# A change to a kernel

A Trainium2 kernel in Tile for eight cores. Each change is traced through the code before it is run; then its result is given, and at the end why.

## The inputs

From the reference program:

~~~python
kernel_name = 'mk_conv_preact_d2_conv_nhwc192_68cd6d'
~~~

The reference program's inputs, by name, type and shape, before any split over the cores:

~~~text
x: bfloat16 [8, 96, 96, 192]
L0_conv_W_in: bfloat16 [192, 384]
L0_conv_b_in: bfloat16 [384]
L0_conv_conv_w: bfloat16 [384, 1, 3, 3]
L0_conv_ln_g: bfloat16 [384]
L0_conv_ln_b: bfloat16 [384]
L0_conv_W_out: bfloat16 [384, 192]
L0_conv_b_out: bfloat16 [192]
L1_conv_dw_kernel: bfloat16 [7, 7, 1, 192]
L1_conv_dw_bias: bfloat16 [192]
L1_conv_ln_gamma: bfloat16 [192]
L1_conv_ln_beta: bfloat16 [192]
L1_conv_w0: bfloat16 [192, 768]
L1_conv_b0: bfloat16 [768]
L1_conv_w1: bfloat16 [768, 192]
L1_conv_b1: bfloat16 [192]
L1_conv_gamma: bfloat16 [192]
~~~

## The kernel

This version passes the check below. Parts that the changes do not touch are left out, as marked.

~~~python
import math
from concourse import mybir, masks
from concourse.libnrt import ArmIdentity
from concourse.kernels.custom_comms.operand import get_peer_info
AL = mybir.AluOpType
AF = mybir.ActivationFunctionType
BF = mybir.dt.bfloat16
F32 = mybir.dt.float32
I32 = mybir.dt.int32
AX = mybir.AxisListType
H = 96
C = 192
C2 = 384
NB = 12
NB7 = 24
DEC = 0.6
NT = 5
ORDERED = {mybir.EngineType.PE, mybir.EngineType.Activation, mybir.EngineType.DVE, mybir.EngineType.Pool}
RB = 14
TPH = [5, 5, 5, 5, 4]
def input_shard_spec():
    return {"x": (("core_a", "core_b", "hbm"), None, None, None)}
def compute(tc, nc, ins, emit, late=None):
    pe, dve, act, pool, sp = nc.tensor, nc.vector, nc.scalar, nc.gpsimd, nc.sync
# ... lines 25 to 29 left out
    ):
        xh = bp.tile([128, 96, C], BF, name="xh", offset=0)
        xw = bp.tile([128, 96, C], BF, name="xw", offset=37248)
        z = [bp.tile([97, 98, 98], BF, name=f"z{i}", offset=74496 + 19232 * i) for i in range(2)]
        for a, b in ((0, 5), (5, 20), (20, 45), (45, 70), (70, 96)):
            sp.dma_start(out=xh[:96, a:b], in_=x[:, a:b, :])
        Win = bp.tile([96, 2, C2], BF, name="Win", offset=131648)
        sp.dma_start(out=Win[:], in_=ins["L0_conv_W_in"][:, :].rearrange("(h p) d -> p h d", h=2))
        bin_ = bp.tile([97, C2], BF, name="bin_", offset=133184)
        sp.dma_start(out=bin_[96:97, :], in_=ins["L0_conv_b_in"][:].unsqueeze(0))
        kraw = bp.tile([128, NB, 9], BF, name="kraw", offset=136224)
        for g in range(4):
            sp.dma_start(out=kraw[32 * g:32 * g + 32], in_=ins["L0_conv_conv_w"][:, 0, :, :].rearrange("(b c) u v -> c b (u v)", c=32))
        brow = bp.tile([96, C], BF, name="brow", offset=136448)
        sp.dma_start(out=brow[:], in_=x[95])
        di = bp.tile([96, 98], I32, name="di", offset=129984)
        df = bp.tile([96, 98], F32, name="df", offset=130400)
        ee = bp.tile([96, 98], F32, name="ee", offset=130816)
        eq = bp.tile([96, 98], F32, name="eq", offset=131232)
        MW = cp.tile([128, 98], BF, name="MW")
        MH = cp.tile([128, 99], BF, name="MH")
# ... lines 51 to 62 left out
        ident = cp.tile([128, 128], BF, name="ident")
        masks.make_identity(nc, ident[:])
        identf = cp.tile([128, 128], F32, name="identf")
        dve.tensor_copy(identf[:], ident[:])
        ri = cp.tile([128, 48], I32, name="ri")
        rf = cp.tile([128, 48], F32, name="rf")
        Et = cp.tile([128, 48], F32, name="Et")
        Eb = cp.tile([128, 48], F32, name="Eb")
# ... lines 71 to 75 left out
        mask32 = cp.tile([128, 32], F32, name="mask32")
        dve.tensor_reduce(mask32[:], ident[:].rearrange("p (g c) -> p c g", c=32), AX.X, AL.add)
        mask8 = cp.tile([128, 8], F32, name="mask8")
        dve.tensor_reduce(mask8[:], ident[:].rearrange("p (g c) -> p c g", c=8), AX.X, AL.add)
        A8 = cp.tile([128, 16, 8], F32, name="A8")
        dve.tensor_copy(A8[:], mask8[:].unsqueeze(1).broadcast_to((128, 16, 8)))
        A8b = cp.tile([8, 128], BF, name="A8b")
        dve.tensor_copy(A8b[:].rearrange("p (s c) -> p s c", c=8), A8[0:8])
        bo4 = cp.tile([128, 32], BF, name="bo4")
# ... lines 85 to 87 left out
        G6 = cp.tile([96, 16, 6], F32, name="G6")
# ... lines 89 to 91 left out
        ones = cp.tile([128, 128], BF, name="ones")
        dve.memset(ones[:], 1.0)
        mhalf = cp.tile([128, 16], F32, name="mhalf")
        pool.memset(mhalf[:], -0.5)
        def rsqrt_eps(out, var, eps, n):
            pool.tensor_scalar(var, var, 0.0, eps, AL.max, AL.add)
            pool.tensor_tensor(out, var, mhalf[:out.shape[0], :n], AL.pow)
        def newton(y, v, tmp):
            yi = y.bitcast(I32)
            dve.tensor_single_scalar(yi, v.bitcast(I32), 1, AL.logical_shift_right)
            dve.tensor_scalar(yi, yi, -1, 0x5F3759DF, AL.mult, AL.add)
            for _ in range(2):
                dve.tensor_tensor(tmp, y, y, AL.mult)
                dve.scalar_tensor_tensor(tmp, tmp, -0.5, v, AL.mult, AL.mult)
                dve.scalar_tensor_tensor(y, tmp, 1.5, y, AL.add, AL.mult)
        kp3 = cp.tile([128, NB, 4, 4], BF, name="kp3")
# ... lines 108 to 115 left out
        xTb = bp.tile([97, 2, 4, 98], BF, name="xTb", offset=133952)
        Pb = bp.tile([128, NB, 4, 49], BF, name="Pb", offset=112960)
# ... lines 118 to 120 left out
        corrE = [bp.tile([128, 48, 48], BF, name=f"corrE{i}", offset=118464 + 4608 * i) for i in range(2)]
# ... lines 122 to 125 left out
        W1 = bp.tile([128, NB, 2, 2, 2, 2, 32], BF, name="W1", offset=148416)
# ... lines 127 to 135 left out
        Wp = bp.tile([97, 2, C2], BF, name="Wp", offset=146496)
        bo_full = cp.tile([128, C], BF, name="bo_full")
        b1_full = cp.tile([128, C], BF, name="b1_full")
        dwb = cp.tile([128, NB7], F32, name="dwb")
        b0p = cp.tile([128, 6], F32, name="b0p")
        D4 = bp.tile([128, NB7, 180], BF, name="D4", offset=136896)
        kpad = bp.tile([96, 2, 225], BF, name="kpad", offset=145536)
        q4 = cp.tile([128, NB, 4, 48], BF, name="q4")
        KPS = NB7 * 225 + 64
        kscr = nc.dram_tensor("kscr", [8 * KPS], BF)
        dsc = cp.tile([128, 4], F32, name="dsc")
        d1, d2 = -0.1 * DEC, -0.1 * DEC * DEC
        for f in range(4):
            for g in range(4):
                far = (g < 2, g >= 2, g % 2 == 0, g % 2 == 1)[f]
                dve.memset(dsc[32 * g:32 * g + 32, f:f + 1], d2 if far else d1)
        with (
            tc.psum_pool(name="gram", bufs=1) as gp,
            tc.psum_pool(name="zps", bufs=4) as zp,
            tc.psum_pool(name="border", bufs=3) as pp,
            tc.manual_schedule(engines=ORDERED),
        ):
            def ps():
                return pp.tile([128, 512], F32, name="b")
            g_ = gp.tile([96, 2, 96], F32, name="g")
            ssum = bp.tile([96, 2, 96], F32, name="ssum", offset=137632)
            ind = bp.tile([96, 98], BF, name="ind", offset=136896)
            zrow = bp.tile([98, 98], BF, name="zrow", offset=137216)
            dve.memset(ind[:], 1.0)
            dve.memset(ind[:, 0:98:97], 0.0)
            for w0_ in range(0, 96, 5):
                n = min(5, 96 - w0_)
                for hf in range(2):
                    zt = zp.tile([98, 5, 99], F32, name="zt")
                    for k in range(n):
                        w = w0_ + k
                        kr = 128 if w < 20 else 96
                        xs = xh[:kr, w, 96 * hf:96 * hf + 96]
                        pe.matmul(zt[:96, k, :], xs, MH[:kr], start=True, stop=True)
                        pe.matmul(g_[:, hf, :], xs, xs,
                                  start=w == 0 and hf == 0, stop=w == 95 and hf == 1, skip_group_check=True)
                    o = z[hf][:96, :, 1 + w0_:1 + w0_ + n]
                    i_ = zt[:96, :n, :98].rearrange("c w h -> c h w")
                    if hf == 0:
                        act.activation(o, i_, AF.Copy)
                    else:
                        dve.tensor_copy(o, i_)
                    dve.tensor_copy(ssum[:, hf, w0_:w0_ + n], zt[:96, :n, 98])
                if w0_ == 10:
                    t_ = ps()
                    pe.matmul(t_[:98, :98], MH[:96, :98], ind[:], start=True, stop=False)
                    pe.matmul(t_[:98, :98], ind[:], MW[:96], start=False, stop=True)
                    act.activation(zrow[:], t_[:98, :98], AF.Copy)
                    sp.dma_start(out=z[1][96:97, :, :], in_=zrow[:])
                    for k in range(4):
                        a, b = 24 * k, 24 * (k + 1)
                        sp.dma_start(out=xw[:96, a:b], in_=x[a:b].rearrange("h w c -> w h c"))
                    Wc = cp.tile([128, NB, C], BF, name="Wc")
                    gl = cp.tile([128, NB], BF, name="gl")
                    for g in range(4):
                        sp.dma_start(out=Wc[32 * g:32 * g + 32], in_=ins["L0_conv_W_out"][:, :].rearrange("(b c) d -> c b d", c=32))
                        sp.dma_start(out=gl[32 * g:32 * g + 32], in_=ins["L0_conv_ln_g"][:].rearrange("(b c) -> c b", c=32))
                    Wo = bp.tile([128, 3, C], BF, name="Wo", offset=127680)
                    sp.dma_start(out=Wo[:], in_=ins["L0_conv_W_out"][:, :].rearrange("(b c) d -> c b d", c=128))
                    lnb = cp.tile([128, 3], BF, name="lnb")
                    sp.dma_start(out=lnb[:], in_=ins["L0_conv_ln_b"][:].rearrange("(b c) -> c b", c=128))
                    rows = cp.tile([1, 4, C], BF, name="rows")
                    sp.dma_start(out=rows[:, 0], in_=ins["L0_conv_b_out"][:].unsqueeze(0))
                    sp.dma_start(out=rows[:, 1], in_=ins["L1_conv_gamma"][:].unsqueeze(0))
                    sp.dma_start(out=rows[:, 2], in_=ins["L1_conv_b1"][:].unsqueeze(0))
                    k49 = bp.tile([49, C], BF, name="k49", offset=129600)
                    sp.dma_start(out=k49[:], in_=ins["L1_conv_dw_kernel"][:, :, :, :].rearrange("a b o c -> (a b o) c"))
                    dwb8 = cp.tile([8, NB7], BF, name="dwb8")
                    sp.dma_start(out=dwb8[:], in_=ins["L1_conv_dw_bias"][:].rearrange("(c b) -> c b", c=8))
                    w0 = cp.tile([96, 2, 768], BF, name="w0")
                    sp.dma_start(out=w0[:], in_=ins["L1_conv_w0"][:, :].rearrange("(h p) d -> p h d", h=2))
                    lg1 = cp.tile([96, 2], BF, name="lg1")
                    sp.dma_start(out=lg1[:], in_=ins["L1_conv_ln_gamma"][:].rearrange("(h p) -> p h", h=2))
                    lb1 = cp.tile([96, 2], BF, name="lb1")
                    sp.dma_start(out=lb1[:], in_=ins["L1_conv_ln_beta"][:].rearrange("(h p) -> p h", h=2))
                    b0 = cp.tile([128, 6], BF, name="b0")
                    sp.dma_start(out=b0[:], in_=ins["L1_conv_b0"][:].rearrange("(m p) -> p m", p=128))
                    w1 = cp.tile([128, 6, C], BF, name="w1")
                    sp.dma_start(out=w1[:], in_=ins["L1_conv_w1"][:, :].rearrange("(m p) d -> p m d", p=128))
            def wpass(h0, alt=False):
                n = min(5, 96 - h0)
                for hf in range(2):
                    zt = zp.tile([98, 5, 99], F32, name="zt")
                    o = z[hf][:96, 1 + h0:1 + h0 + n, :]
                    for k in range(n):
                        pe.matmul(zt[:96, k, :98], xw[:, h0 + k, 96 * hf:96 * hf + 96], MW[:], start=k == 0 or not (hf or alt), stop=not (hf or alt), skip_group_check=True)
                    if hf or alt:
                        pe.matmul(zt[:96, :n, :98], ident[:96, :96], o, start=False, stop=True, skip_group_check=True)
                    if hf or alt:
                        act.activation(o, zt[:96, :n, :98], AF.Copy)
                    else:
                        dve.tensor_tensor(o, zt[:96, :n, :98], o, AL.add)
            st1 = cp.tile([96, 2, 2], F32, name="st1")
            junk = bp.tile([97, 97], F32, name="junk", offset=135520)
            dve.tensor_reduce(st1[:, :, 0], ssum[:], AX.X, AL.add)
            for hf in range(2):
                dve.scalar_tensor_tensor(junk[:96, :96], g_[:, hf, :], 1.0, identf[:96, :96], AL.mult, AL.mult, accum_out=st1[:, hf, 1:2])
            wq = list(range(0, 96, 5))
            def fill(n=1, alt=False):
                for _ in range(min(n, len(wq))):
                    wpass(wq.pop(0), alt)
            fill(3)
            gsb = ps()
            pe.matmul(gsb[:96, :4], G6[:].rearrange("p a b -> p (a b)"), st1[:].rearrange("p a b -> p (a b)"), start=True, stop=True)
            gs = gsb[:96, :4].rearrange("p (a b) -> p a b", a=2)
            mu1 = cp.tile([96, 2], F32, name="mu1")
            v1 = cp.tile([96, 2], F32, name="v1")
            mu2_ = cp.tile([96, 2], F32, name="mu2_")
            r1 = cp.tile([96, 2], F32, name="r1")
            tb1 = cp.tile([96, 2], BF, name="tb1")
# ... lines 251 to 253 left out
            dve.scalar_tensor_tensor(v1[:], gs[:, :, 1], inv, v1[:], AL.mult, AL.subtract)
            dve.tensor_scalar(v1[:], v1[:], 0.0, 1e-5, AL.max, AL.add)
            newton(r1[:], v1[:], mu2_[:])
            dve.scalar_tensor_tensor(tb1[:], mu1[:], -1.0, r1[:], AL.mult, AL.mult)
            for hf in range(2):
                dve.tensor_scalar(Wp[:96, hf, :], Win[:, hf, :], r1[:, hf:hf + 1], None, AL.mult)
            for f in range(4):
                src = (xw[:96, 0, :], brow[:], xh[:96, 0, :], xh[:96, 95, :])[f]
                t_ = ps()
                for hf in range(2):
                    pe.matmul(t_[:96, 96 * hf:96 * hf + 96], src[:, 96 * hf:96 * hf + 96], ident[:96, :96], start=True, stop=True)
                act.activation(xTb[:96, :, f, 1:97], t_[:96, :192].rearrange("p (a b) -> p a b", a=2), AF.Copy)
                fill(1, f < 3)
            bpv = ps()
            for hf in range(2):
                pe.matmul(bpv[96:97, :C2], tb1[:, hf:hf + 1], Win[:, hf, :], start=hf == 0, stop=hf == 1)
            dve.tensor_tensor(Wp[96:97, 1, :], bpv[96:97, :C2], bin_[96:97, :], AL.add)
            fill()
            grp = [(2, 3), (0, 1), (1, 3), (0, 2)]
            n_ev = 0
            for f in range(4):
                for u in range(2):
                    g = grp[f][u]
                    t_ = ps()
                    tv = t_[:, :147].rearrange("p (k s) -> p k s", k=3)
                    for k3 in range(3):
                        for hf in range(2):
                            k = 96 + hf
                            pe.matmul(tv[:, k3, :], Wp[:k, hf, 128 * k3:128 * k3 + 128], xTb[:k, hf, f, u:u + 97:2],
                                      start=hf == 0, stop=hf == 1)
                    for k4 in range(4):
# ... lines 285 to 292 left out
            for b0_ in range(0, NB, 6):
                for f in range(4):
                    t_ = ps()
                    tv = t_[:, :288].rearrange("p (k s) -> p k s", k=6)
                    for kb in range(6):
                        for v in range(2):
# ... lines 299 to 304 left out
                            else:
                                for g in range(4):
                                    pe.matmul(tv[32 * g:32 * g + 32, kb, :], W1[:, b0_ + kb, a, b, g // 2, f - 2], rhs,
                                              start=v == 0, stop=v == 1, tile_position=(0, 32 * g), skip_group_check=True)
                    if f % 2:
                        dve.tensor_scalar(q4[:, b0_:b0_ + 6, f, :], tv, dsc[:, f:f + 1], None, AL.mult)
                    else:
                        act.activation(q4[:, b0_:b0_ + 6, f, :], tv, AF.Copy, scale=dsc[:, f:f + 1])
                    fill()
            fill(99)
        moff = [0, 11520, 23040, 34560, 46080]
        mixed = [bp.tile([128, NB, 2, TPH[t], 48], BF, name=f"mixed{t}", offset=moff[t]) for t in range(NT)]
        W4off = [[118464 + 6144 * b for b in range(3)], [0, 6144, 12288], [18432, 24576, 30720]]
        W4 = [[bp.tile([128, NB7, 128], BF, name=f"W4_{a}{b}", offset=W4off[a][b]) for b in range(3)] for a in range(3)]
        def build_W4(eng, a, k0=0, k1=24):
            for k in range(k0, k1):
                b, c = k // 8, k % 8
                o = W4[a][b][:].rearrange("p k (i j c) -> p k i j c", i=4, j=4)[:, :, :, :, c]
                i_ = D4[:].rearrange("p k (x y) -> p k x y", x=12)[:, :, 4 * a:4 * a + 4, 4 * b:4 * b + 4]
                if eng is act:
                    act.activation(o, i_, AF.Copy, scale=mask8[:, c:c + 1])
                else:
                    eng.tensor_scalar(o, i_, mask8[:, c:c + 1], None, AL.mult)
        bc_pool = tc.psum_pool(name="bps", bufs=5)
        pp = bc_pool.__enter__()
        with tc.psum_pool(name="acc", bufs=1) as ap_:
            S1 = ap_.tile([128, 480], F32, name="S1")
            S2 = ap_.tile([128, 480], F32, name="S2")
            SZ = ap_.tile([64, 480], F32, name="SZ")
            def ps():
                return pp.tile([128, 512], F32, name="b")
            def prep0():
                pool.memset(kpad[:], 0.0)
                for hf in range(2):
                    t_ = ps()
                    pe.matmul(t_[:96, :49], k49[:, 96 * hf:96 * hf + 96], ident[:49, :49], start=True, stop=True)
                    act.activation(kpad[:, hf].rearrange("p (x y) -> p x y", x=15)[:, 4:11, 4:11], t_[:96, :49].rearrange("p (x y) -> p x y", x=7), AF.Copy)
                for hf in range(2):
                    sp.dma_start(out=kscr[:].rearrange("(c e) -> c e", c=8)[4 * hf:4 * hf + 4, :NB7 * 225].rearrange("c (b e) -> c b e", b=NB7), in_=kpad[:, hf])
                zt64 = cp.tile([8, 64], BF, name="zt64")
                dve.memset(zt64[:], 0.0)
                sp.dma_start(out=kscr[:].rearrange("(c e) -> c e", c=8)[:, NB7 * 225:], in_=zt64[:])
                for pi in range(4):
                    for pj in range(4):
                        s_ = kscr[:].rearrange("(c e) -> c e", c=8)[:, 15 * pi + pj:15 * pi + pj + NB7 * 225].rearrange("c (b e) -> c b e", b=NB7)[:, :, :180]
                        p0 = (pi * 4 + pj) * 8
                        sp.dma_start(out=D4[p0:p0 + 8], in_=s_)
            def prep1():
                t_ = ps()
                lnbb = bp.tile([128, 3, 128], BF, name="lnbb", offset=128832)
                dve.tensor_copy(lnbb[:], lnb[:].unsqueeze(2).broadcast_to((128, 3, 128)))
                for m in range(3):
                    pe.matmul(t_[:, :C], lnbb[:, m], Wo[:, m], start=m == 0, stop=False)
                pe.matmul(t_[:, :C], ones[:1, :], rows[:, 0], start=False, stop=True)
                dve.tensor_copy(bo_full[:], t_[:, :C])
                dve.tensor_tensor(rows[:, 3], rows[:, 1], rows[:, 2], AL.mult)
                t_ = ps()
                pe.matmul(t_[:, :2 * C], ones[:1, :], rows[:, 1:4:2].rearrange("p a c -> p (a c)") if False else rows[:, 1:3].rearrange("p a c -> p (a c)"), start=True, stop=True)
                gfull = cp.tile([128, C], BF, name="gfull")
                dve.tensor_copy(gfull[:], t_[:, :C])
                dve.tensor_tensor(w1[:], w1[:], gfull[:].unsqueeze(1).broadcast_to((128, 6, C)), AL.mult)
                t_ = ps()
                pe.matmul(t_[:, :C], ones[:1, :], rows[:, 3], start=True, stop=True)
                dve.tensor_copy(b1_full[:].rearrange("p (b c) -> p c b", c=8), t_[:, :C].rearrange("p (c b) -> p c b", c=8))
                t_ = ps()
                pe.matmul(t_[:, :NB7], A8b[:], dwb8[:], start=True, stop=True)
                dve.tensor_copy(dwb[:], t_[:, :NB7])
                t_ = ps()
                for m in range(6):
                    for hf in range(2):
                        pe.matmul(t_[:, m:m + 1], w0[:, hf, 128 * m:128 * m + 128], lb1[:, hf:hf + 1], start=hf == 0, stop=hf == 1)
                dve.tensor_tensor(b0p[:], t_[:, :6], b0[:], AL.add)
                lg1f = cp.tile([96, 2], F32, name="lg1f")
                dve.tensor_single_scalar(lg1f[:], lg1[:], math.sqrt(C), AL.mult)
                for hf in range(2):
                    dve.tensor_scalar(w0[:, hf], w0[:, hf], lg1f[:, hf:hf + 1], None, AL.mult)
            def prep2():
                for k in range(0, NB, 3):
                    dve.tensor_tensor(Wc[:, k:k + 3], Wc[:, k:k + 3], gl[:, k:k + 3].unsqueeze(2).broadcast_to((128, 3, C)), AL.mult)
            def prep3():
                t_ = ps()
                for kb in range(NB):
                    pe.matmul(t_[:, :C], ones[:], Wc[:, kb], start=kb == 0, stop=kb == NB - 1)
                cm = cp.tile([128, C], F32, name="cm")
                dve.tensor_single_scalar(cm[:], t_[:, :C], 1.0 / (4 * C2), AL.mult)
                for k in range(0, NB, 3):
                    dve.tensor_tensor(Wc[:, k:k + 3], Wc[:, k:k + 3], cm[:].unsqueeze(1).broadcast_to((128, 3, C)), AL.subtract)
            corrs = [bp.tile([128, 48, 48], BF, name=f"corr{i}", offset=64960 + 4608 * i) for i in range(2)]
            def corr_of(kb):
                return (corrE if kb < 2 else corrs)[kb % 2]
            def load_xp(t):
                nph = TPH[t]
                M = nph * 24
                if t in (2, 3):
                    xp = bp.tile([120, 16, C], BF, name="xp", offset=145536, bufs=2)
                else:
                    xp = sm.tile([120, 16, C], BF, name="ost", bufs=2)
                for ph in range(nph):
                    h0 = 4 * (5 * t + ph)
                    sp.dma_start(
                        out=xp[24 * ph:24 * ph + 24].rearrange("p (d e) c -> p d (e c)", d=4),
                        in_=x[h0:h0 + 4].rearrange("d (w e) c -> w d (e c)", e=4),
                    )
                (dve if t < 3 else pool).tensor_tensor(xp[:M], xp[:M], bo_full[:M].unsqueeze(1).broadcast_to((M, 16, C)), AL.add)
                xps[t] = xp
            xps = {}
            def do_corr(kb):
                co = corr_of(kb)
                R = RB
                bc = lambda ap, n, ax: ap
                def outer(o, e, e0, n1, q, q0, n2, eng=pool):
                    eng.tensor_tensor(o, e[:, e0:e0 + n1].unsqueeze(2).broadcast_to((128, n1, n2)),
                                       q[:, q0:q0 + n2].unsqueeze(1).broadcast_to((128, n1, n2)), AL.mult)
                def outer2(o, q, q0, n1, e, e0, n2):
                    pool.tensor_tensor(o, q[:, q0:q0 + n1].unsqueeze(2).broadcast_to((128, n1, n2)),
                                       e[:, e0:e0 + n2].unsqueeze(1).broadcast_to((128, n1, n2)), AL.mult)
                qt, qb, ql, qr = (q4[:, kb, f] for f in range(4))
                outer(co[:, 0:R, :], Et, 0, R, qt, 0, 48, dve if kb > 1 else pool)
                outer(co[:, 48 - R:48, :], Eb, 48 - R, R, qb, 0, 48)
                outer2(co[:, R:48 - R, 0:R], ql, R, 48 - 2 * R, Et, 0, R)
                outer2(co[:, R:48 - R, 48 - R:48], qr, R, 48 - 2 * R, Eb, 48 - R, R)
                tmp = sm.tile([128, 4, RB, RB], BF, name="ctmp")
                for k, (r0, s0, q, e) in enumerate([(0, 0, ql, Et), (0, 48 - R, qr, Eb), (48 - R, 0, ql, Et), (48 - R, 48 - R, qr, Eb)]):
                    outer2(tmp[:, k], q, r0, R, e, s0, R)
                    pool.tensor_tensor(co[:, r0:r0 + R, s0:s0 + R], co[:, r0:r0 + R, s0:s0 + R], tmp[:, k], AL.add)
            def do_proj(kb):
                Pq = bp.tile([128, 49, 49], BF, name="Pq", offset=55296, bufs=2)
                for r0 in range(0, 49, 10):
                    n = min(10, 49 - r0)
                    t_ = ps()
                    for hf in range(2):
                        k = 96 + hf
                        for g in range(4):
                            pi, pj = g // 2, g % 2
                            pe.matmul(t_[32 * g:32 * g + 32, :n * 49], Wp[:k, hf, 32 * kb:32 * kb + 32],
                                      z[hf][:k, 2 * r0 + pi:2 * r0 + pi + 2 * n - 1:2, pj:pj + 97:2],
                                      start=hf == 0, stop=hf == 1, tile_position=(0, 32 * g))
                    act.activation(Pq[:, r0:r0 + n, :], t_[:, :n * 49].rearrange("p (r s) -> p r s", s=49), AF.Copy)
                return Pq
            def do_conv(kb, Pq):
                co = corr_of(kb)
                sqs = []
                for t in range(NT):
                    nph = TPH[t]
                    t_ = ps()
                    N = nph * 48
# ... lines 451 to 459 left out
                    sq = sm.tile([128, 480], BF, name="sq", bufs=6)
# ... lines 461 to 463 left out
            def do_stats(kb, sqs):
                def one(S, qd, src):
                    pe.matmul(S[32 * qd:32 * qd + 32, :src.shape[1]], bo4[:], src, start=kb == 0, stop=kb == NB - 1,
                              tile_position=(0, 32 * qd), skip_group_check=True)
                mf = [mixed[t][:, kb].rearrange("p i r s -> p (i r s)") for t in range(NT)]
                for t in range(4):
                    one(S1, t, mf[t])
                one(SZ, 0, mf[4])
                for t in range(4):
                    one(S2, t, sqs[t][:])
                one(SZ, 1, sqs[4][:, :384])
# ... lines 475 to 494 left out
            m_ = bp.tile([128, 480], F32, name="lnm", offset=76416)
            v_ = bp.tile([128, 480], F32, name="lnv", offset=78336)
            act.activation(m_[:], S1[:], AF.Square, scale=1.0 / C2)
            dve.scalar_tensor_tensor(v_[:], S2[:], 1.0 / C2, m_[:], AL.mult, AL.subtract)
            m4 = bp.tile([32, 384], F32, name="lnm4", offset=81792)
            v4 = bp.tile([32, 384], F32, name="lnv4", offset=83328)
            act.activation(m4[:], SZ[0:32, :384], AF.Square, scale=1.0 / C2)
            dve.scalar_tensor_tensor(v4[:], SZ[32:64, :384], 1.0 / C2, m4[:], AL.mult, AL.subtract)
        x1 = [bp.tile([120, NB7, 16, 8], BF, name=f"x1_{t}", offset=55296 + 6144 * t) for t in range(NT)]
        xhp = bp.tile([128, NB7, 26, 26], BF, name="xhp", offset=86016)
        rT = cp.tile([120, NT, 4, 4], F32, name="rT")
        gst = cp.tile([128, 4, NT], F32, name="gst")
        S4 = cp.tile([128, 4, 2], F32, name="S4")
        mu2 = cp.tile([128, 4], F32, name="mu2")
        v2 = cp.tile([128, 4], F32, name="v2")
        r2 = cp.tile([128, 4], F32, name="r2")
        t2 = cp.tile([128, 4], F32, name="t2")
        n2 = cp.tile([128, 4], F32, name="n2")
        def to_patches(t, j, t_, on_dve, gram):
            nph = TPH[t]
            M = nph * 24
# ... lines 516 to 531 left out
        ):
            cyc = [0]
            def ps():
                k = cyc[0] % 6
                cyc[0] += 1
                return pp.tile([128, 512], F32, name="b") if k < 5 else p2.tile([128, 512], F32, name="b2")
            def pt2():
                return tp.tile([128, 512], F32, name="tp")
            def wout(t, i, j, banks, o=0):
                M = TPH[t] * 24
                for kb in range(NB):
                    for g in range(4):
                        mf = mixed[t][32 * g:32 * g + 32, kb, i].rearrange("p r s -> p (r s)")
                        pe.matmul(banks[g][:M, o:o + C], mf[:, j:j + 2 * M - 1:2],
                                  Wc[32 * g:32 * g + 32, kb, :], start=kb == 0, stop=kb == NB - 1,
                                  tile_position=(32 * g, 0))
            def resid(t, i, j, banks, o=0):
                M = TPH[t] * 24
                for g in range(4):
                    po, pj = 1 - g // 2, 1 - g % 2
                    pos = (2 * i + po) * 4 + 2 * j + pj
                    dve.scalar_tensor_tensor(
                        x1[t][:M, :, pos, :].rearrange("p b c -> p c b"),
                        banks[g][:M, o:o + C].rearrange("p (c b) -> p c b", c=8),
                        rT[:M, t, i * 2 + j, g:g + 1],
                        xps[t][:M, pos, :].rearrange("p (c b) -> p c b", c=8), AL.mult, AL.add)
# ... lines 558 to 560 left out
            gram_ = gpool.tile([128, 512], F32, name="gram")
            gram = gram_[:].rearrange("p (j m) -> p j m", j=4)
            tbk = [ps(), ps(), gram_, pt2()]
            def rt_t(t):
                src, base = (v_, 32 * (t % 4)) if t < 4 else (v4, 0)
                nph = TPH[t]
                M = nph * 24
                for i in range(2):
                    for j in range(2):
                        o = 16 * (t // 4) + (i * 2 + j) * 4
                        s0 = i * nph * 48 + j
                        pe.matmul(tbk[t % 4][:M, o:o + 4], src[base:base + 4, s0:s0 + 2 * M - 1:2],
                                  identf[base:base + 4, base:base + 4], start=True, stop=True)
            def rt_e(t):
                M = TPH[t] * 24
                o = 16 * (t // 4)
                dve.tensor_scalar(rT[:M, t].rearrange("p a g -> p (a g)"), tbk[t % 4][:M, o:o + 16], 0.0, 1e-5, AL.max, AL.add)
            def rt_s(a, b, M):
                act.activation(rT[:M, a:b], rT[:M, a:b], AF.Sqrt)
                dve.reciprocal(rT[:M, a:b], rT[:M, a:b])
# ... lines 581 to 588 left out
            warm = cp.tile([1, 1], F32, name="warm")
# ... lines 590 to 619 left out
            junk2 = sm.tile([128, 128], BF, name="jk", bufs=2)
# ... lines 621 to 633 left out
        with (
            tc.psum_pool(name="dconv", bufs=2) as pc,
            tc.psum_pool(name="dtb", bufs=1) as pt,
            tc.psum_pool(name="dmisc", bufs=3) as pm,
            tc.manual_schedule(engines=ORDERED),
        ):
            yc = bp.tile([128, NB7, 120], BF, name="yc", offset=49152)
            yb = bp.tile([120, 16, C], BF, name="yb", offset=148416)
            def conv(t, b0_, b1_):
                nph = TPH[t]
                M = nph * 24
                for b4 in range(b0_, b1_):
                    cps = pc.tile([128, 512], F32, name="cps")
                    cv = cps[:, :480].rearrange("p (k m) -> p k m", k=4)
                    for k in range(4):
                        blk = 4 * b4 + k
                        for a in range(3):
                            for b in range(3):
                                pe.matmul(cv[:, k, :M], W4[a][b][:, blk, :],
                                          xhp[:, blk, 5 * t + a:5 * t + a + nph, b:b + 24],
                                          start=a + b == 0, stop=a + b == 4)
                    dve.tensor_tensor(yc[:, 4 * b4:4 * b4 + 4, :M], cv[:, :, :M],
                                      dwb[:, 4 * b4:4 * b4 + 4].unsqueeze(2).broadcast_to((128, 4, M)), AL.add)
            todo = []
            rate = [4]
            flipped = [0]
            scaled = [0]
            def pump(n):
                for _ in range(n):
                    if not todo or flipped[0] < todo[0][0]:
                        return
                    todo.pop(0)[1]()
            def back(t):
                M = TPH[t] * 24
                tb = pt.tile([128, NB7, 16, 8], BF, name="tb")
                for blk in range(NB7):
                    pe.transpose(tb[:M, blk].rearrange("p s c -> p (s c)"), yc[:, blk, :M], ident[:])
                bs = sm.tile([120, 16, 6], F32, name="bs")
                mean = sm.tile([120, 16], F32, name="mean")
                var = sm.tile([120, 16], F32, name="var")
                rs = sm.tile([120, 16], F32, name="rs")
                nm = sm.tile([120, 16], F32, name="nm")
                def stat(q):
                    dve.bn_stats(bs[:M, q, :], tb[:M, :, q, :])
                def finish():
                    dve.tensor_tensor(nm[:M], bs[:M, :, 1], bs[:M, :, 4], AL.subtract)
                    dve.tensor_tensor(var[:M], bs[:M, :, 2], bs[:M, :, 5], AL.add)
                    dve.scalar_tensor_tensor(nm[:M], nm[:M], 48.0, nm[:M], AL.mult, AL.mult)
                    dve.tensor_tensor(mean[:M], bs[:M, :, 1], bs[:M, :, 4], AL.add)
                    dve.scalar_tensor_tensor(var[:M], nm[:M], C * 1e-6, var[:M], AL.add, AL.add)
                    dve.tensor_single_scalar(mean[:M], mean[:M], 0.5, AL.mult)
                    newton(rs[:M], var[:M], nm[:M])
                    pool.tensor_tensor(x1[t][:M], x1[t][:M],
                                       b1_full[:M].rearrange("p (b c) -> p b c", c=8).unsqueeze(2).broadcast_to((M, NB7, 16, 8)), AL.add)
                def scale(q):
                    o = yb[:M, 15 - q, :].rearrange("p (c b) -> p c b", c=8)
                    i_ = tb[:M, :, q, :].rearrange("p b c -> p c b")
                    dve.tensor_scalar(o, i_, mean[:M, q:q + 1], rs[:M, q:q + 1], AL.subtract, AL.mult)
                    scaled[0] += 1
                todo.extend([(0, lambda q=q: stat(q)) for q in range(16)])
                todo.append((0, finish))
                todo.extend([(4 * t + (15 - q) // 4 - 3, lambda q=q: scale(q)) for q in range(15, -1, -1)])
            def flip(t, p4):
                M = TPH[t] * 24
                while scaled[0] < 16 * t + 4 * p4 + 4:
                    pump(1)
                flipped[0] += 1
                yT = bp.tile([96, 2, 4, 120], BF, name="yT", offset=41472, bufs=4)
                t_ = pm.tile([128, 512], F32, name="m")
                tv = t_[:].bitcast(BF)[:, :960].rearrange("p (h s m) -> p h s m", h=2, s=4)
                for hf in range(2):
                    for s in range(4):
                        pe.transpose(tv[:96, hf, s, :M], yb[:M, 4 * p4 + s, 96 * hf:96 * hf + 96], ident[:M, :M])
                act.activation(yT[:, :, :, :M], tv[:96, :, :, :M], AF.Copy)
                return yT
            def mlp1(t, p4, yT):
                M = TPH[t] * 24
                hT = bp.tile([128, 6, 4, 120], BF, name="hT", offset=136896, bufs=2)
                for m in range(6):
                    t_ = pm.tile([128, 512], F32, name="m")
                    tv = t_[:, :480].rearrange("p (s m) -> p s m", s=4)
                    for hf in range(2):
                        pe.matmul(tv[:, :, :M], w0[:, hf, 128 * m:128 * m + 128], yT[:, hf, :, :M],
                                  start=hf == 0, stop=hf == 1)
                    act.activation(hT[:, m, :, :M], tv[:, :, :M], AF.Gelu, bias=b0p[:, m:m + 1])
                return hT
            def mlp2(t, p4, ost, hT):
                M = TPH[t] * 24
                for s2 in range(2):
                    t_ = pm.tile([128, 512], F32, name="m")
                    tv = t_[:, :384].rearrange("p (s c) -> p s c", s=2)
                    for s in range(2):
                        for m in range(6):
                            pe.matmul(tv[:M, s, :], hT[:, m, 2 * s2 + s, :M], w1[:, m, :], start=m == 0, stop=m == 5)
                    p0 = 4 * p4 + 2 * s2
                    dve.tensor_tensor(ost[:M, p0:p0 + 2, :].rearrange("p s (c b) -> p s c b", c=8),
                                      tv[:M].rearrange("p s (c b) -> p s c b", c=8),
                                      x1[t][:M, :, p0:p0 + 2, :].rearrange("p b s c -> p s c b"), AL.add)
                    pump(rate[0])
            for j in range(4):
                v = xhp[:, 6 * j:6 * j + 6, 1:8, 1:25]
                dve.tensor_scalar(v, v, r2[:, j:j + 1], t2[:, j:j + 1], AL.mult, AL.add)
                v = xhp[:, 6 * j:6 * j + 6, 8:25, 1:25]
                act.activation(v, v, AF.Identity, scale=r2[:, j:j + 1], bias=t2[:, j:j + 1])
                if j:
                    conv(0, j - 1, j)
            conv(0, 3, 6)
            back(0)
            for b4 in range(6):
                pump((5, 6, 6, 4, 4, 4)[b4])
                conv(1, b4, b4 + 1)
            yts = [flip(0, 0), flip(0, 1)]
            hT = mlp1(0, 0, yts.pop(0))
            pump(16)
            back(1)
            for n in range(4 * NT):
                t, p4 = n // 4, n % 4
                nph = TPH[t]
                M = nph * 24
                last = t == NT - 1
                rate[0] = 3 if t + 2 < NT else 6
                if p4 == 0:
                    ost = sm.tile([120, 16, C], BF, name="ost", bufs=2)
                nx = mlp1((n + 1) // 4, (n + 1) % 4, yts.pop(0)) if n + 1 < 4 * NT else None
                if n + 2 < 4 * NT:
                    yts.append(flip((n + 2) // 4, (n + 2) % 4))
                mlp2(t, p4, ost, hT)
                hT = nx
                if p4 < 3 and t + 2 < NT:
                    for b4 in (2 * p4, 2 * p4 + 1):
                        conv(t + 2, b4, b4 + 1)
                        pump(rate[0])
                if p4 == 3 and t + 2 < NT:
                    while scaled[0] < 16 * (t + 2):
                        pump(1)
                    back(t + 2)
                if late and t == NT - 3 and p4 == 2:
                    late(bp)
                if t >= NT - 3:
                    emit(t, ost, nph, M, p4, p4 + 1)
                elif p4 % 2:
                    emit(t, ost, nph, M, p4 - 1, p4 + 1)
def kernel(tc, ins, outs):
    nc = tc.nc
    out = outs[0]
    pieces = [(t, d, d + 2) for t in range(NT - 3) for d in (0, 2)] + [(t, d, d + 1) for t in range(NT - 3, NT) for d in range(4)]
    early = [k for k in pieces if k[0] < NT - 2]
    stages = {(t, a): nc.dram_tensor(f"stage{t}{a}", [8, TPH[t], b - a, 96, 192], BF) for t, a, b in early}
    soff = {(3, 0): 0, (3, 1): 12288, (3, 2): 86016, (3, 3): 98304, (4, 0): 24576, (4, 1): 110592, (4, 2): 122880, (4, 3): 55296}
# ... lines 783 to 787 left out
    def open_block(keys):
        cm = tc.collective(replica_groups=[list(range(8))], shared_outs=[stages[k][:] for k in keys], sems=len(keys),
                           alternate_barrier_sems=True)
        state["cm"], state["cc"] = cm, cm.__enter__()
        state["sems"] = dict(zip(keys, state["cc"].sems))
    def late(bp):
        state["cm"].__exit__(None, None, None)
        for t, a, b in pieces:
            if t >= NT - 2:
                stages[t, a] = bp.tile([TPH[t] * 24, 8, 4 * (b - a), C], BF, name=f"late{t}{a}", offset=soff[t, a])
        open_block([(t, a) for t, a, b in pieces if (t, a) not in first])
    first = [(t, a) for t, a, b in early if t < NT - 3 or a < 2]
    open_block(first)
    def emit(t, ost, nph, M, d0, d1):
        h0, h1 = 20 * t, 20 * t + 4 * nph
        part = stages[t, d0]
        cc, recv = state["cc"], state["sems"][t, d0]
        sb = t >= NT - 2
        for arm in tc.SwitchCoreId([mybir.EngineType.Pool], n=n_arm):
            r = arm.logical % 8
            dst = at[arm.logical - r]
            if sb:
                o, i_ = part[:, r], ost[:M, 4 * d0:4 * d1]
            else:
                o, i_ = part[r].rearrange("ph d (w e) c -> ph w d (e c)", e=4), ost[:M, 4 * d0:4 * d1].rearrange("p a c -> p (a c)")
            cc.remote_dma(o, i_, remote_sem=recv, pid=dst.pnc, routing_id=dst.rid,
                          dma_engine_mask=get_peer_info(arm.pa, dst).peer_dma_mask)
            if r == 0:
                tot = 0
                for q in range(8):
                    src = at[arm.logical + q]
                    tot += bin(get_peer_info(src, arm.pa).peer_dma_mask).count("1")
                cc.wait_inc(recv, tot, acquire=[part[:]])
        for ph in range(nph):
            if sb:
                for d in range(d0, d1):
                    nc.sync.dma_start(out=out[:, h0 + 4 * ph + d].rearrange("r (w e) c -> w r (e c)", e=4),
                                      in_=part[24 * ph:24 * ph + 24, :, 4 * (d - d0):4 * (d - d0) + 4].rearrange("w r e c -> w r (e c)"), cond=is0)
            else:
                a, b = h0 + 4 * ph + d0, h0 + 4 * ph + d1
                nc.sync.dma_start(
# ... lines 829 to 833 left out
~~~

## The check

Each version is built for the chip and then run in the instruction-level simulator with its race detector on. The run must end, and the outputs must be finite and agree with the reference within bounds. A version can fail by a data race, a semaphore race, a deadlock, NaN or inf, wrong values, a read of memory that it has not written, or a refusal by the build. The simulator fills memory that was never written with NaN and refuses most reads of bytes that still belong to an earlier tile. Tile gives a tile its slot at its first write; tiles of one tag take their slots in the order in which the code first writes them, while other ready work may be reordered; a deadlock over slots is found when the kernel is built.

## Change 1, to the kernel above

~~~diff
--- before.py
+++ after.py
@@ -207,12 +207,18 @@
                     sp.dma_start(out=k49[:], in_=ins["L1_conv_dw_kernel"][:, :, :, :].rearrange("a b o c -> (a b o) c"))
                     dwb8 = cp.tile([8, NB7], BF, name="dwb8")
                     sp.dma_start(out=dwb8[:], in_=ins["L1_conv_dw_bias"][:].rearrange("(c b) -> c b", c=8))
-                    w0 = cp.tile([96, 2, 768], BF, name="w0")
-                    sp.dma_start(out=w0[:], in_=ins["L1_conv_w0"][:, :].rearrange("(h p) d -> p h d", h=2))
-                    lg1 = cp.tile([96, 2], BF, name="lg1")
-                    sp.dma_start(out=lg1[:], in_=ins["L1_conv_ln_gamma"][:].rearrange("(h p) -> p h", h=2))
-                    lb1 = cp.tile([96, 2], BF, name="lb1")
-                    sp.dma_start(out=lb1[:], in_=ins["L1_conv_ln_beta"][:].rearrange("(h p) -> p h", h=2))
+                    w0 = cp.tile([128, 2, 768], BF, name="w0")
+                    sp.dma_start(out=w0[:, 0], in_=ins["L1_conv_w0"][0:128, :])
+                    for u in range(2):
+                        sp.dma_start(out=w0[64 * u:64 * u + 64, 1], in_=ins["L1_conv_w0"][128:192, :])
+                    lg1 = cp.tile([128, 2], BF, name="lg1")
+                    sp.dma_start(out=lg1[:, 0:1], in_=ins["L1_conv_ln_gamma"][0:128].unsqueeze(1))
+                    for u in range(2):
+                        sp.dma_start(out=lg1[64 * u:64 * u + 64, 1:2], in_=ins["L1_conv_ln_gamma"][128:192].unsqueeze(1))
+                    lb1 = cp.tile([128, 2], BF, name="lb1")
+                    sp.dma_start(out=lb1[:, 0:1], in_=ins["L1_conv_ln_beta"][0:128].unsqueeze(1))
+                    for u in range(2):
+                        sp.dma_start(out=lb1[64 * u:64 * u + 64, 1:2], in_=ins["L1_conv_ln_beta"][128:192].unsqueeze(1))
                     b0 = cp.tile([128, 6], BF, name="b0")
                     sp.dma_start(out=b0[:], in_=ins["L1_conv_b0"][:].rearrange("(m p) -> p m", p=128))
                     w1 = cp.tile([128, 6, C], BF, name="w1")
@@ -372,9 +378,9 @@
                 t_ = ps()
                 for m in range(6):
                     for hf in range(2):
-                        pe.matmul(t_[:, m:m + 1], w0[:, hf, 128 * m:128 * m + 128], lb1[:, hf:hf + 1], start=hf == 0, stop=hf == 1)
+                        pe.matmul(t_[:, m:m + 1], w0[:128 >> hf, hf, 128 * m:128 * m + 128], lb1[:128 >> hf, hf:hf + 1], start=hf == 0, stop=hf == 1)
                 dve.tensor_tensor(b0p[:], t_[:, :6], b0[:], AL.add)
-                lg1f = cp.tile([96, 2], F32, name="lg1f")
+                lg1f = cp.tile([128, 2], F32, name="lg1f")
                 dve.tensor_single_scalar(lg1f[:], lg1[:], math.sqrt(C), AL.mult)
                 for hf in range(2):
                     dve.tensor_scalar(w0[:, hf], w0[:, hf], lg1f[:, hf:hf + 1], None, AL.mult)
@@ -698,38 +704,49 @@
                 while scaled[0] < 16 * t + 4 * p4 + 4:
                     pump(1)
                 flipped[0] += 1
-                yT = bp.tile([96, 2, 4, 120], BF, name="yT", offset=41472, bufs=4)
+                yT = bp.tile([128, 2, 4, 120], BF, name="yT", offset=41472, bufs=4)
                 t_ = pm.tile([128, 512], F32, name="m")
                 tv = t_[:].bitcast(BF)[:, :960].rearrange("p (h s m) -> p h s m", h=2, s=4)
-                for hf in range(2):
-                    for s in range(4):
-                        pe.transpose(tv[:96, hf, s, :M], yb[:M, 4 * p4 + s, 96 * hf:96 * hf + 96], ident[:M, :M])
-                act.activation(yT[:, :, :, :M], tv[:96, :, :, :M], AF.Copy)
+                for s in range(4):
+                    pe.transpose(tv[:, 0, s, :M], yb[:M, 4 * p4 + s, :128], ident[:M, :M])
+                    pe.transpose(tv[:, 1, s, :M], yb[:M, 4 * p4 + s, 128:].unsqueeze(1).broadcast_to((M, 2, 64)), ident[:M, :M])
+                act.activation(yT[:, :, :, :M], tv[:, :, :, :M], AF.Copy)
                 return yT
             def mlp1(t, p4, yT):
                 M = TPH[t] * 24
                 hT = bp.tile([128, 6, 4, 120], BF, name="hT", offset=136896, bufs=2)
-                for m in range(6):
-                    t_ = pm.tile([128, 512], F32, name="m")
-                    tv = t_[:, :480].rearrange("p (s m) -> p s m", s=4)
-                    for hf in range(2):
-                        pe.matmul(tv[:, :, :M], w0[:, hf, 128 * m:128 * m + 128], yT[:, hf, :, :M],
-                                  start=hf == 0, stop=hf == 1)
-                    act.activation(hT[:, m, :, :M], tv[:, :, :M], AF.Gelu, bias=b0p[:, m:m + 1])
-                return hT
+                def pair(m0):
+                    ts = [pm.tile([128, 512], F32, name="m") for _ in range(2)]
+                    tv = [t_[:, :480].rearrange("p (s m) -> p s m", s=4)[:, :, :M] for t_ in ts]
+                    ws = [slice(128 * (m0 + u), 128 * (m0 + u) + 128) for u in range(2)]
+                    def full(u):
+                        pe.matmul(tv[u], w0[:, 0, ws[u]], yT[:, 0, :, :M], start=u == 0, stop=u == 1, skip_group_check=True)
+                    full(0)
+                    for u in range(2):
+                        r = slice(64 * u, 64 * u + 64)
+                        pe.matmul(tv[u], w0[r, 1, ws[u]], yT[r, 1, :, :M], start=u == 1, stop=u == 0,
+                                  tile_position=(64 * u, 0), skip_group_check=True)
+                    full(1)
+                    for u in range(2):
+                        act.activation(hT[:, m0 + u, :, :M], tv[u], AF.Gelu, bias=b0p[:, m0 + u:m0 + u + 1])
+                return hT, pair
             def mlp2(t, p4, ost, hT):
                 M = TPH[t] * 24
-                for s2 in range(2):
-                    t_ = pm.tile([128, 512], F32, name="m")
-                    tv = t_[:, :384].rearrange("p (s c) -> p s c", s=2)
-                    for s in range(2):
-                        for m in range(6):
-                            pe.matmul(tv[:M, s, :], hT[:, m, 2 * s2 + s, :M], w1[:, m, :], start=m == 0, stop=m == 5)
-                    p0 = 4 * p4 + 2 * s2
-                    dve.tensor_tensor(ost[:M, p0:p0 + 2, :].rearrange("p s (c b) -> p s c b", c=8),
-                                      tv[:M].rearrange("p s (c b) -> p s c b", c=8),
-                                      x1[t][:M, :, p0:p0 + 2, :].rearrange("p b s c -> p s c b"), AL.add)
-                    pump(rate[0])
+                cur = [None]
+                def part(q):
+                    s2, s = q // 2, q % 2
+                    if s == 0:
+                        cur[0] = pm.tile([128, 512], F32, name="m")
+                    tv = cur[0][:, :384].rearrange("p (s c) -> p s c", s=2)
+                    for m in range(6):
+                        pe.matmul(tv[:M, s, :], hT[:, m, q, :M], w1[:, m, :], start=m == 0, stop=m == 5)
+                    if s:
+                        p0 = 4 * p4 + 2 * s2
+                        dve.tensor_tensor(ost[:M, p0:p0 + 2, :].rearrange("p s (c b) -> p s c b", c=8),
+                                          tv[:M].rearrange("p s (c b) -> p s c b", c=8),
+                                          x1[t][:M, :, p0:p0 + 2, :].rearrange("p b s c -> p s c b"), AL.add)
+                        pump(rate[0])
+                return part
             for j in range(4):
                 v = xhp[:, 6 * j:6 * j + 6, 1:8, 1:25]
                 dve.tensor_scalar(v, v, r2[:, j:j + 1], t2[:, j:j + 1], AL.mult, AL.add)
@@ -743,7 +760,9 @@
                 pump((5, 6, 6, 4, 4, 4)[b4])
                 conv(1, b4, b4 + 1)
             yts = [flip(0, 0), flip(0, 1)]
-            hT = mlp1(0, 0, yts.pop(0))
+            hT, pair = mlp1(0, 0, yts.pop(0))
+            for m0 in (0, 2, 4):
+                pair(m0)
             pump(16)
             back(1)
             for n in range(4 * NT):
@@ -754,10 +773,17 @@
                 rate[0] = 3 if t + 2 < NT else 6
                 if p4 == 0:
                     ost = sm.tile([120, 16, C], BF, name="ost", bufs=2)
-                nx = mlp1((n + 1) // 4, (n + 1) % 4, yts.pop(0)) if n + 1 < 4 * NT else None
+                nx, pair = mlp1((n + 1) // 4, (n + 1) % 4, yts.pop(0)) if n + 1 < 4 * NT else (None, lambda m0: None)
+                part = mlp2(t, p4, ost, hT)
+                pair(0)
+                part(0)
+                pair(2)
+                part(1)
+                pair(4)
                 if n + 2 < 4 * NT:
                     yts.append(flip((n + 2) // 4, (n + 2) % 4))
-                mlp2(t, p4, ost, hT)
+                part(2)
+                part(3)
                 hT = nx
                 if p4 < 3 and t + 2 < NT:
                     for b4 in (2 * p4, 2 * p4 + 1):
~~~

### Trace

1. Hunks, in order.
 - `w0`, `lg1`, `lb1` grow from 96 to 128 partitions. Column 0 holds channels 0..127; column 1 holds channels 128..191 twice, at partitions 0..63 and 64..127.
 - `prep1`: the `b0p` matmuls slice `128 >> hf` rows, and `lg1f` becomes [128, 2].
 - `flip`: `yT` takes 128 partitions. Transposes cover 128 channels, then a broadcast 2 x 64.
 - `mlp1` returns `hT, pair`; each pair takes two "m" banks and uses row tiles (0,0) and (64,0).
 - `mlp2` returns `part(q)`; one "m" bank spans two parts.
 - The prologue calls `pair(0)`, `pair(2)`, `pair(4)`.
 - The main loop interleaves pairs and parts, and moves `flip(n+2)` between `pair(4)` and `part(2)`.

2. Weights: is every byte written before use? `w0[:, 0]` receives rows 0..127 of a 192 x 768 matrix. The loop writes `w0[0:64, 1]` and `w0[64:128, 1]` from rows 128..191. `lg1` and `lb1` get the same pattern. Each tile is thus complete on 128 partitions. Bytes per partition stay at 2*768*2 = 3072 for `w0` and 4 each for the small ones. `lg1f` is written over all 128 rows from a full `lg1`, and the two in-place scalings cover both columns, so both copies of the tail are scaled alike.

3. Bias: does `b0p` count the tail twice? hf=0 contracts 128 rows; hf=1 contracts `128 >> 1` = 64 rows. The sum is 192 channels, each once. The matmuls precede the scaling of `w0` in the code, and Tile orders that write after the reads. The tail is counted once.

4. `yT` space: 2*4*120*2 = 1920 bytes, times 4 buffers = 7680; 41472 + 7680 = 49152, exactly where `yc` begins. The bytes per partition did not grow. Of the printed late tiles, (4,0) ends at 24576 + 12288 = 36864 and (4,3) starts at 55296. Partitions 96..127 of this range previously belonged to `mixed3` and `mixed4`, both 128 partitions wide and both last read in `wout`, which Tile orders before this write. No live tile shares the bytes.

5. Transposes: with data [M, 128] the output is [128, M]. For s=0, hf=0, it starts at element 0; for hf=1, s=3 at 480 + 360 = 840, ending at 960 at most. That is 1920 bytes, inside one 2 KiB bank. M is 120 or 96, so runs are even, and starts are multiples of 240 bytes, hence word aligned. The Trainium skill's PSUM page says such pairs land at their own addresses, and that a transpose overwrites, so eight in one bank do not disturb each other.

6. Is the broadcast operand legal? `yb[:M, 4 * p4 + s, 128:].unsqueeze(1).broadcast_to((M, 2, 64))` keeps partitions in dim 0 and adds a free step of 0 with count 2, which an operand's step/count pairs can state. Flattened, column 64*u + c is channel 128 + c: 128 columns against 128 output partitions. The remaining uncertainty is a builder check on a three-dimensional transpose input; no printed line shows a refusal. The ACT copy then reads all 128 partitions, all written, for `:M` columns.

7. `pair(m0)` by hand, bank A = `ts[0]`, bank B = `ts[1]`:
 - `full(0)`: A, start=True, stop=False, K=128.
 - u=0: A, rows 0..63, start=False, stop=True, position (0,0).
 - u=1: B, rows 64..127, start=True, stop=False, position (64,0).
 - `full(1)`: B, start=False, stop=True, K=128.
 Each group opens once and sums 128 + 64 channels. Weight column m0+u matches `hT[:, m0 + u]` and `b0p`. All four write the same 128 partitions and the same columns of their bank, so the written-bits are right. The values equal the old 96 + 96 split.

8. Can different row tiles meet in one bank? The two 64-row tiles may run together, but they go to A and B, two separate live "m" tiles. In A, `full(0)` and the rows 0..63 tile share array rows; in B, the rows 64..127 tile and `full(1)` share rows. Within a pair no bank receives two disjoint row tiles. Matmuls also start and complete in program order, as the Trainium skill's TensorE page states. The skill does not measure a change from 128-row to 64-row tiling into one bank, so a little risk stays. Position (64,0) matches operands starting at partition 64.

9. Slots of "m": bank use is `dconv` 2, `dtb` 6144 bytes = 3, `dmisc` 3, total 8 as before. Does an interleaving need a fourth? At n=0 the order is pair(0): two; part(0): one, held; pair(2): two; part(1) ends the held one; pair(4): two; flip: one; part(2)/(3): one. During pair(2) the held tile plus two makes three, and pair(0)'s two are freed by Gelus already ahead in ACT order. The first of pair(4) may need part(1)'s bank, freed by the DVE add placed before it. First writes follow creation: `ts[0]` in `full(0)`, `ts[1]` in u=1. A middle trip uses 9 allocations. At n=18 there is no flip; at n=19 `pair` is a no-op lambda and only parts run. Nothing waits on a later instruction.

10. `hT`, 2 buffers: at n, `nx` takes the buffer of n-1, whose four parts were issued in the previous trip. part(q) reads `hT[:, m, q, :M]`; old index `2 * s2 + s` equals q for 0..3. All three pairs of n+1 are issued before the next trip's parts.

11. Moved flip: can the `while scaled[0] < ...` loops spin? flip N runs with `flipped[0]` = N, and needs scales of group N, whose guard is N-3. part(1)'s pump now sees `flipped` one lower, so it may return early, and the flip's loop catches up. At n = 4t+3, before `back(t + 2)`, flips through 4t+5 are done, count 4t+6; the last needed guard is 4(t+1)+3-3 = 4t+4. The loop ends and `tb` is drained before reuse. A `yb` group is overwritten only after its earlier flip, by the same guard. For t=0 the prologue is unchanged: 29 pumps, then `pump(16)`, cover 33 items before `back(1)`.

12. `x1` and `ost`: `finish` for t is popped before any scale of t, hence before flip(t,0) at n = 4t-2, so `x1[t]` has its bias before part(1) of (t,0). Parts 1 and 3 write positions 4*p4..4*p4+3 before `emit`. Part of `emit` is left out, but its input range is unchanged.

13. Weighing: no certain fault appears. The riskiest new access is the row-tiled pair; `tv[u]` with u-specific banks closes the bank conflict, and the start/stop flags close the sum. The broadcast transpose operand and the tiling switch leave moderate risk of a refusal or a flagged conflict. The forecast is that the version passes.

Verdict before the run: it passes the check (chance of passing: 77 in 100).

### Result

The version was refused by the build.

~~~text
AssertionError: matmul: the stationary operand (lhsT) lowers to [[3072, 120], [0, 2], [1, 64]], which must be a [K, M] pattern with exactly one free dimension (got 3 dims including the partition dim); slice or rearrange lhsT so its free dims merge (the compiler back end: "RHS AP can only have one free dimension")
~~~

## Trying a fix

The message refuses the stationary operand of a matmul. `3072` is the row of `yb`, 16 * 192 elements, and `120` is M at t=0. `[0, 2], [1, 64]` comes from `.unsqueeze(1).broadcast_to((M, 2, 64))` in `flip`, first reached by `flip(0, 0)`: a transpose takes its data as lhsT, and a zero step cannot merge with a unit step. Step 6 weighed only whether such a pattern can be stated. No other printed transpose has two free dimensions. A repair that keeps the paired row tiles must give both pair members a 64-row remainder in opposite array halves, from plain slices. Overlapping chunks 0..127 and 64..191 do: the first lacks 128..191, found in rows 64..127 of column 1; the second lacks 0..63, found in rows 0..63 of column 0. This avoids a transpose output starting at partition 64.

~~~diff
--- before.py
+++ after.py
@@ -209,15 +209,12 @@
                     sp.dma_start(out=dwb8[:], in_=ins["L1_conv_dw_bias"][:].rearrange("(c b) -> c b", c=8))
                     w0 = cp.tile([128, 2, 768], BF, name="w0")
-                    sp.dma_start(out=w0[:, 0], in_=ins["L1_conv_w0"][0:128, :])
                     for u in range(2):
-                        sp.dma_start(out=w0[64 * u:64 * u + 64, 1], in_=ins["L1_conv_w0"][128:192, :])
+                        sp.dma_start(out=w0[:, u], in_=ins["L1_conv_w0"][64 * u:64 * u + 128, :])
                     lg1 = cp.tile([128, 2], BF, name="lg1")
-                    sp.dma_start(out=lg1[:, 0:1], in_=ins["L1_conv_ln_gamma"][0:128].unsqueeze(1))
                     for u in range(2):
-                        sp.dma_start(out=lg1[64 * u:64 * u + 64, 1:2], in_=ins["L1_conv_ln_gamma"][128:192].unsqueeze(1))
+                        sp.dma_start(out=lg1[:, u:u + 1], in_=ins["L1_conv_ln_gamma"][64 * u:64 * u + 128].unsqueeze(1))
                     lb1 = cp.tile([128, 2], BF, name="lb1")
-                    sp.dma_start(out=lb1[:, 0:1], in_=ins["L1_conv_ln_beta"][0:128].unsqueeze(1))
                     for u in range(2):
-                        sp.dma_start(out=lb1[64 * u:64 * u + 64, 1:2], in_=ins["L1_conv_ln_beta"][128:192].unsqueeze(1))
+                        sp.dma_start(out=lb1[:, u:u + 1], in_=ins["L1_conv_ln_beta"][64 * u:64 * u + 128].unsqueeze(1))
                     b0 = cp.tile([128, 6], BF, name="b0")
                     sp.dma_start(out=b0[:], in_=ins["L1_conv_b0"][:].rearrange("(m p) -> p m", p=128))
@@ -379,5 +376,6 @@
                 for m in range(6):
                     for hf in range(2):
-                        pe.matmul(t_[:, m:m + 1], w0[:128 >> hf, hf, 128 * m:128 * m + 128], lb1[:128 >> hf, hf:hf + 1], start=hf == 0, stop=hf == 1)
+                        pe.matmul(t_[:, m:m + 1], w0[64 * hf:128, hf, 128 * m:128 * m + 128], lb1[64 * hf:128, hf:hf + 1], start=hf == 0, stop=hf == 1,
+                                  tile_position=(64 * hf, 0))
                 dve.tensor_tensor(b0p[:], t_[:, :6], b0[:], AL.add)
                 lg1f = cp.tile([128, 2], F32, name="lg1f")
@@ -710,5 +708,5 @@
                 for s in range(4):
                     pe.transpose(tv[:, 0, s, :M], yb[:M, 4 * p4 + s, :128], ident[:M, :M])
-                    pe.transpose(tv[:, 1, s, :M], yb[:M, 4 * p4 + s, 128:].unsqueeze(1).broadcast_to((M, 2, 64)), ident[:M, :M])
+                    pe.transpose(tv[:, 1, s, :M], yb[:M, 4 * p4 + s, 64:192], ident[:M, :M])
                 act.activation(yT[:, :, :, :M], tv[:, :, :, :M], AF.Copy)
                 return yT
@@ -721,10 +719,10 @@
                     ws = [slice(128 * (m0 + u), 128 * (m0 + u) + 128) for u in range(2)]
                     def full(u):
-                        pe.matmul(tv[u], w0[:, 0, ws[u]], yT[:, 0, :, :M], start=u == 0, stop=u == 1, skip_group_check=True)
+                        pe.matmul(tv[u], w0[:, u, ws[u]], yT[:, u, :, :M], start=u == 0, stop=u == 1, skip_group_check=True)
                     full(0)
                     for u in range(2):
-                        r = slice(64 * u, 64 * u + 64)
-                        pe.matmul(tv[u], w0[r, 1, ws[u]], yT[r, 1, :, :M], start=u == 1, stop=u == 0,
-                                  tile_position=(64 * u, 0), skip_group_check=True)
+                        r = slice(64 - 64 * u, 128 - 64 * u)
+                        pe.matmul(tv[u], w0[r, 1 - u, ws[u]], yT[r, 1 - u, :, :M], start=u == 1, stop=u == 0,
+                                  tile_position=(64 - 64 * u, 0), skip_group_check=True)
                     full(1)
                     for u in range(2):
~~~

Both transposes now take [M, 128] slices with one free dimension, so this refusal goes. Each pair member sums 128 + 64 channels once, and `b0p` sums 0..127 and 128..191. Tile sizes, "m" allocations and transpose counts stay the same. New is the explicit position (64, 0) in the bias matmuls, the same form that `pair` uses. The main risk is a hidden fault behind the refusal, in row tiles or in the interleaved slots; it seems moderate. Chance of passing: 80 in 100.

The patched version passed the check.

The pass confirms that the build accepts the plain slices and that the outputs agree with the reference within bounds; the patched version was not run on a chip. The patch cures the fault for the check and keeps the paired row tiles, giving up only the doubled tail. The explicit `tile_position=(64 * hf, 0)` was not tested alone. The cause says "Step 6 weighed only whether such a pattern can be stated"; step 6 also named "a builder check on a three-dimensional transpose input".

## Why change 1 failed

The rule that decides the case comes from the message: the stationary operand must have exactly one free dimension. The Trainium skill's TensorE page gives a transpose as `out = in.T @ identity`, a matmul whose stationary operand is the one already transposed, so the data fills that place. Before the change each transpose in `flip` took `96 * hf:96 * hf + 96`, one contiguous run, which met the rule.

On a chip. The build refuses this version, so no program exists and nothing reaches a chip.

The trace in hindsight. Step 6 went wrong. It held that the broadcast adds "a free step of 0 with count 2, which an operand's step/count pairs can state", and flattened it to 128 columns. That applied the general operand format without asking which side of the transpose `yb` feeds. It noticed the three dimensions, then set the risk aside with "no printed line shows a refusal".

Step 13 did name a refusal of this operand as a risk, but weighed it too lightly.

Steps 4, 9 and 11 hold on recount: 7680 bytes for `yT`, nine "m" tiles per middle trip, 29 + 16 pumps against 33 items. The patched version keeps the pairing over two banks that steps 7 and 8 defended, with the row halves swapped, and it passed.

To carry over. When a change feeds a broadcast or rearranged slice to a transpose or as lhsT, write out its step/count pairs and check that the free dimensions merge into one. A step of 0 before a step of 1 does not merge, and the build refuses it.
